# Reordering the per-tile step of a hand-synchronised attention and FFN kernel across the tensor, scalar, vector and GpSimd engines

A Trainium2 kernel in raw Bass, reviewed for correctness before it was run.

## The reference

~~~python
import numpy as np
import jax
import jax.numpy as jnp
def _softmax(x, axis=-1):
    return jax.nn.softmax(x, axis=axis)
def _gelu(x):
    return jax.nn.gelu(x, approximate=True)
def _silu(x):
    return jax.nn.silu(x)
def _sigmoid(x):
    return jax.nn.sigmoid(x)
def _layernorm(x, axis=-1, eps=1e-05):
    m = jnp.mean(x, axis=axis, keepdims=True)
    v = jnp.var(x, axis=axis, keepdims=True)
    return (x - m) / jnp.sqrt(v + eps)
def _scatter_add(tgt, idx, src, axis=0):
    return tgt.at[idx].add(src)
def _segment_sum(src, seg, n):
    return jax.ops.segment_sum(src, seg, n)
kernel_name = 'mk_adaln_d1_jaxref_r8_b7d60c'
def setup_inputs(seed: int=0):
    np.random.seed(seed)
    _w = jnp.asarray
    def _L0_attn_setup():
        import jax, jax.numpy as jnp
        import numpy as np
        B, T, HID = (1, 256, 256)
        H = 16
        D = HID // H
        EPS = 1e-05
        def _layer_norm(x, eps=1e-05):
            mu = jnp.mean(x, axis=-1, keepdims=True)
            var = jnp.mean((x - mu) ** 2, axis=-1, keepdims=True)
            return (x - mu) * jax.lax.rsqrt(var + eps)
        def _feature_map(x, gamma, beta):
            return _layer_norm(x * gamma + beta)
        key = jax.random.key(seed)
        ks = jax.random.split(key, 8)
        s = HID ** (-0.5)
        return {'hidden_states': jax.random.normal(ks[0], (B, T, HID), jnp.float32), 'Wq': jax.random.normal(ks[1], (HID, HID), jnp.float32) * s, 'Wk': jax.random.normal(ks[2], (HID, HID), jnp.float32) * s, 'Wv': jax.random.normal(ks[3], (HID, HID), jnp.float32) * s, 'Wo': jax.random.normal(ks[4], (HID, HID), jnp.float32) * s, 'gamma': 1.0 + 0.1 * jax.random.normal(ks[5], (D,), jnp.float32), 'beta': 0.1 * jax.random.normal(ks[6], (D,), jnp.float32)}
    _L0_attn_in = _L0_attn_setup()
    def _L0_ffn_setup():
        import jax, jax.numpy as jnp
        import numpy as np
        DIM_IN = 256
        DIM_HIDDEN = 1024
        key = jax.random.key(seed)
        k_x, k_g, k_u, k_d = jax.random.split(key, 4)
        s_in = 1.0 / np.sqrt(DIM_IN)
        s_hid = 1.0 / np.sqrt(DIM_HIDDEN)
        x = jax.random.normal(k_x, (4, 256, DIM_IN), dtype=jnp.float32)
        w_gate = jax.random.uniform(k_g, (DIM_HIDDEN, DIM_IN), jnp.float32, -s_in, s_in)
        w_up = jax.random.uniform(k_u, (DIM_HIDDEN, DIM_IN), jnp.float32, -s_in, s_in)
        w_down = jax.random.uniform(k_d, (DIM_IN, DIM_HIDDEN), jnp.float32, -s_hid, s_hid)
        return {'x': x, 'w_gate': w_gate, 'w_up': w_up, 'w_down': w_down}
    _L0_ffn_in = _L0_ffn_setup()
    _L0_c = _w((lambda *s: np.random.randn(*s).astype(np.float32) * 0.05)(4, 256))
    _L0_wmod = _w((lambda *s: np.random.randn(*s).astype(np.float32) * 0.05)(256, 6 * 256) * 256 ** (-0.5))
    _d = {'L0_attn_hidden_states': _L0_attn_in['hidden_states'], 'L0_attn_Wq': _L0_attn_in['Wq'], 'L0_attn_Wk': _L0_attn_in['Wk'], 'L0_attn_Wv': _L0_attn_in['Wv'], 'L0_attn_Wo': _L0_attn_in['Wo'], 'L0_attn_gamma': _L0_attn_in['gamma'], 'L0_attn_beta': _L0_attn_in['beta'], 'L0_ffn_w_gate': _L0_ffn_in['w_gate'], 'L0_ffn_w_up': _L0_ffn_in['w_up'], 'L0_ffn_w_down': _L0_ffn_in['w_down'], 'L0_c': _L0_c, 'L0_wmod': _L0_wmod}
    _x0 = _d['L0_attn_hidden_states']
    _d['L0_attn_hidden_states'] = jax.random.normal(jax.random.fold_in(jax.random.key(seed), 1), (4, 1024, 256), dtype=_x0.dtype)
    del _x0
    return _d
def reference(L0_attn_hidden_states, L0_attn_Wq, L0_attn_Wk, L0_attn_Wv, L0_attn_Wo, L0_attn_gamma, L0_attn_beta, L0_ffn_w_gate, L0_ffn_w_up, L0_ffn_w_down, L0_c, L0_wmod):
    def _L0_attn_ref(hidden_states, Wq, Wk, Wv, Wo, gamma, beta):
        import jax, jax.numpy as jnp
        import numpy as np
        B, T, HID = (1, 256, 256)
        H = 16
        D = HID // H
        EPS = 1e-05
        def _layer_norm(x, eps=1e-05):
            mu = jnp.mean(x, axis=-1, keepdims=True)
            var = jnp.mean((x - mu) ** 2, axis=-1, keepdims=True)
            return (x - mu) * jax.lax.rsqrt(var + eps)
        def _feature_map(x, gamma, beta):
            return _layer_norm(x * gamma + beta)
        b, t, _ = hidden_states.shape
        q = (hidden_states @ Wq.T).reshape(b, t, H, D)
        k = (hidden_states @ Wk.T).reshape(b, t, H, D)
        v = (hidden_states @ Wv.T).reshape(b, t, H, D)
        q = _feature_map(q, gamma, beta)
        k = _feature_map(k, gamma, beta)
        q = q * D ** (-0.5)
        attn = jnp.einsum('bqhd,bkhd->bhqk', q, k) ** 2
        mask = jnp.tril(jnp.ones((t, t), dtype=bool))
        attn = jnp.where(mask, attn, 0.0)
        o = jnp.einsum('bhqk,bkhd->bqhd', attn, v)
        z = jnp.sum(attn, axis=-1)
        o = o / (jnp.swapaxes(z, 1, 2)[..., None] + EPS)
        o = o.reshape(b, t, H * D)
        return o @ Wo.T
    def _L0_ffn_ref(x, w_gate, w_up, w_down):
        import jax, jax.numpy as jnp
        import numpy as np
        DIM_IN = 256
        DIM_HIDDEN = 1024
        gate = jnp.einsum('bsd,hd->bsh', x, w_gate)
        up = jnp.einsum('bsd,hd->bsh', x, w_up)
        gated = jax.nn.silu(gate) * up
        return jnp.einsum('bsh,dh->bsd', gated, w_down)
    x = L0_attn_hidden_states
    mod = (_silu(L0_c) @ L0_wmod).reshape(L0_c.shape[0], 6, 1, -1)
    sa, ca, ga, sb, cb, gb = (mod[:, 0], mod[:, 1], mod[:, 2], mod[:, 3], mod[:, 4], mod[:, 5])
    ga = (2 * (ga >= 0) - 1) * jnp.maximum(jnp.abs(ga), 0.25)
    gb = (2 * (gb >= 0) - 1) * jnp.maximum(jnp.abs(gb), 0.25)
    h = _layernorm(x, axis=-1) * (1 + ca) + sa
    x = x + ga * _L0_attn_ref(h, L0_attn_Wq, L0_attn_Wk, L0_attn_Wv, L0_attn_Wo, L0_attn_gamma, L0_attn_beta)
    h = _layernorm(x, axis=-1) * (1 + cb) + sb
    x = x + gb * _L0_ffn_ref(h, L0_ffn_w_gate, L0_ffn_w_up, L0_ffn_w_down)
    return x
_drawn_inputs = setup_inputs
def setup_inputs(seed=0):
    import zlib
    import numpy as np
    out = dict(_drawn_inputs(seed))
    spreads = {}
    factors = {}
    for name, (base, spread) in spreads.items():
        noise = np.random.default_rng([zlib.crc32(name.encode()), seed]).standard_normal(out[name].shape)
        drawn = base * np.exp(spread * noise) if base else spread * noise
        out[name] = jnp.asarray(drawn.astype(out[name].dtype))
    for name, factor in factors.items():
        out[name] = (out[name] * factor).astype(out[name].dtype)
    return out
~~~

## The kernel before

This version passed the check below.

Parts that the change does not touch are left out, as marked.

~~~python
import numpy as np
import concourse.bass as bass
from concourse import mybir
from concourse.alu_op_type import AluOpType as ALU
P = 128
BATCH, SEQ, HID = 4, 1024, 256
HEADS, D = 16, 16
FFN = 1024
LN_EPS = 1e-5
ATT_EPS = 1e-5
KT = HID // P
TILES = BATCH * SEQ // P
TPB = SEQ // P
R = D - 1
NF = R * (R + 1) // 2
PARTS = 3
DV = D + 1
PAIRS = HEADS // 2
HALF = HEADS // 2
MT = FFN // P
ST = 4
SUPERS = TILES // ST
# ... lines 23 to 51 left out
def wait(eng, sem, count):
    if isinstance(count, int) and count <= 0:
        return
    eng.wait_ge(sem, count)
def build(nc, x, w_q, w_k, w_v_t, w_o_t, gamma, beta, w_gate_t, w_up_t, w_down_t, c_t, w_mod, const32, const16, out):
# ... lines 57 to 59 left out
    ACT = mybir.ActivationFunctionType
    AX = mybir.AxisListType
    ctx = ExitStack()
    with ctx:
        def sb(name, shape, dt=F32):
            return ctx.enter_context(nc.sbuf_tensor(name, [P] + shape, dt))
        def ps(name, shape, dt=F32):
            return ctx.enter_context(nc.psum_tensor(name, [P] + shape, dt))
        def sem(name):
            return ctx.enter_context(nc.semaphore(name))
# ... lines 70 to 149 left out
        def _(sp):
# ... lines 151 to 157 left out
            for b in range(BATCH):
                sp.dma_start(xs[:, TPB * b:TPB * (b + 1), :],
                             x[SEQ * b:SEQ * (b + 1), :].rearrange("(t p) d -> p t d", p=P)).then_inc(ld_x if b else ld_x0, 16)
                if b == 0:
                    for i, w in enumerate((w_q, w_k, w_v_t, w_o_t)):
                        sp.dma_start(w_in[:, i, :, :], w.rearrange("(k p) n -> p k n", p=P)).then_inc(
                            ld_qk if i < 2 else ld_vo, 16)
                    sp.dma_start(wmod[:, :, 2 * HID:], mod[:, :, 2 * HID:]).then_inc(ld_mod2, 16)
            sp.wait_ge(pr["mods"], 2)
# ... lines 167 to 175 left out
        def split_product(out_ap, a_hi, a_lo, b_hi, b_lo, ktiles, first=True, last=True):
            mm = None
            for k in range(ktiles):
                for i, (a, b) in enumerate(((a_hi, b_hi), (a_lo, b_hi), (a_hi, b_lo))):
# ... lines 180 to 183 left out
        def _(pe):
# ... lines 185 to 206 left out
            def gate_rows():
# ... lines 208 to 210 left out
                for j, param in enumerate((2, 5)):
                    for b in range(BATCH):
                        dst = (big[1][:, b * HID:(b + 1) * HID] if j == 0 else
                               acc[:, b // 2, (b % 2) * HID:(b % 2 + 1) * HID])
                        for i in range(KT):
# ... lines 216 to 238 left out
            def o_transpose(n):
# ... lines 240 to 243 left out
                mm.then_inc(s["oTp"], 1)
            def o_project(n):
                pe.wait_ge(s["oT_hi"], n + 1)
                pe.wait_ge(s["oT_lo"], n + 1)
# ... lines 248 to 275 left out
                    for h in range(i * HALF, (i + 1) * HALF):
                        mm = by_parts(c2_h[:, h, :], fk_hi[:, h, :], fk_lo[:, h, :], lambda p: vp[:, b, h, p, :], True, True)
                mm.then_inc(s["sdp"], 1)
            def key_features(n, i):
                wait(pe, s[f"fqh{i}"], n)
                for j in range(PAIRS // 2):
                    mm = nc.tensor.matmul(big[i][:, j * 2 * P:(j + 1) * 2 * P], kT[:, i * PAIRS // 2 + j, :], uk,
                                          start=True, stop=True)
                mm.then_inc(s[f"fk{i}p"], 1)
            def scores(n, i):
                pe.wait_ge(s[f"fkh{i}"], n + 1)
                for h in range(HALF):
                    j, e = i * PAIRS // 2 + h // 2, 64 * (h % 2)
                    mm = nc.tensor.matmul(big[i][:, slot(h) * P:(slot(h) + 1) * P], kT[e:e + 64, j, :],
                                          qT[e:e + 64, j, :], start=True, stop=True)
                mm.then_inc(s[f"sc{i}p"], 1)
            def query_features(n, i):
                pe.wait_ge(s[f"at{i}"], n + 1)
                for e in range(2):
                    mm = nc.tensor.matmul(big[i][:, e * 512:(e + 1) * 512], uq[64 * e:64 * e + 64, :],
                                          qT[64 * e:64 * e + 64, i * PAIRS // 2:(i + 1) * PAIRS // 2, :],
                                          start=True, stop=True)
                mm.then_inc(s[f"fq{i}p"], 1)
            def step(n, b, front, back, back2):
                wait(pe, s["yg"], n - 2)
                for c, x16, part, done in ((c0, q16, "q_lo", "qTp"), (c1, k16, "k_lo", "kTp")):
                    pe.wait_ge(s[part], n + 1)
                    for j in range(PAIRS):
                        mm = nc.tensor.transpose(c[:, :].bitcast(F16)[:, j * P:(j + 1) * P],
                                                 x16[:, :, :, :].rearrange("p h r d -> p (h r d)")[:, j * P:(j + 1) * P],
                                                 ident16)
                    mm.then_inc(s[done], 1)
                pe.wait_ge(s["state"], n + 1)
                if back2:
                    o_transpose(n - 2)
                if front:
                    pe.wait_ge(s["qT"], n + 1)
                    x_transpose(n + 1)
                if isinstance(n, int) and n == 0:
                    pe.wait_ge(pr["g1"], 1)
                    pe.wait_ge(pr["modt"], 4)
                pe.wait_ge(s["kT"], n + 1)
                key_features(n, 0)
                key_features(n, 1)
                if front:
                    project_qk(n + 1, 1 - b)
                project_v(n, b)
                pe.wait_ge(s["qT"], n + 1)
                scores(n, 0)
                if back:
                    before(n - 1, 1 - b, 0)
                scores(n, 1)
                if back2:
                    o_project(n - 2)
                pe.wait_ge(s["vr1"], n + 1)
                nc.tensor.matmul(c2[:, 0:HEADS * DV], mix, state[:, :, :].rearrange("p h d -> p (h d)"),
                                 start=True, stop=True).then_inc(s["msp"], 1)
                if back:
                    before(n - 1, 1 - b, 1)
                query_features(n, 0)
                if not front:
                    h2_transpose(0)
                if back:
                    inside(n - 1, 1 - b, 0)
                query_features(n, 1)
                if back:
                    inside(n - 1, 1 - b, 1)
                if front:
                    state_part(n, b)
            wg = [w[:, 0, :].rearrange("p (k n) -> p k n", k=KT) for w in (wf_hi, wf_lo)]
            wu = [w[:, 1, :].rearrange("p (k n) -> p k n", k=KT) for w in (wf_hi, wf_lo)]
            wd = [w[:, 2, :].rearrange("p (m n) -> p m n", m=MT) for w in (wf_hi, wf_lo)]
            def h2_transpose(t):
                pe.wait_ge(fb["xn2"], t + 1)
                first = isinstance(t, int) and t == 0
                for k, c in enumerate((c0, c0 if first else c1)):
                    if first and k == 1:
                        pe.wait_ge(fb["h2"], 1)
                    for i in range(ST):
                        mm = nc.tensor.transpose(c[:, i * P:(i + 1) * P], xn2[:, i, k * P:(k + 1) * P], ident)
                    mm.then_inc(fb["hTp"], 1)
            def gate_up(t, m, buf):
                b = big[m % 2]
                if isinstance(t, int) and t == 0:
                    wait(pe, fb["g"], m - 1)
                else:
                    pe.wait_ge(fb["g"], t * MT + m - 1)
                cols = slice(m * P, (m + 1) * P)
                for w, o, done in ((wg, 0, "gate"), (wu, 512, "up")):
                    split_product(b[:, o:o + 512], lambda k: w[0][:, k, cols], lambda k: w[1][:, k, cols],
                                  lambda k: h2_hi[buf][:, k, :], lambda k: h2_lo[buf][:, k, :], KT).then_inc(fb[done], 1)
            def down(t, m):
                pe.wait_ge(fb["ghi"], t * MT + m + 1)
                pe.wait_ge(fb["glo"], t * MT + m + 1)
                if m == 0:
                    wait(pe, fb["yb"], t)
                for i in range(ST):
                    tok = slice(i * P, (i + 1) * P)
                    mm = split_product(acc[:, i // 2, (i % 2) * HID:(i % 2 + 1) * HID],
                                       lambda k: g_hi[:, m % 2, tok], lambda k: g_lo[:, m % 2, tok],
                                       lambda k: wd[0][:, m, :], lambda k: wd[1][:, m, :], 1,
                                       first=m == 0 and i % 2 == 0, last=m == MT - 1)
                if m == MT - 1:
                    mm.then_inc(fb["down"], 1)
                return mm
            def super_tile(t, buf, last):
                pe.wait_ge(fb["h2hi"], t + 1)
                pe.wait_ge(fb["h2lo"], t + 1)
                for m in range(MT):
                    gate_up(t, m, buf)
                    if m > 0:
                        down(t, m - 1)
                    else:
                        down(t - 1, MT - 1)
                    if m == 3 and not last:
                        h2_transpose(t + 1)
            x_transpose(0)
            pe.wait_ge(pr["wqkhi"], 1)
            pe.wait_ge(pr["wqklo"], 1)
            pe.wait_ge(pr["rows"], 3)
            pe.wait_ge(pr["sel"], 1)
            project_qk(0, 0)
# ... lines 398 to 416 left out
            gate_up(0, 0, 1)
            o_project(TILES - 2)
            pe.wait_ge(s["fqh1"], TILES)
            gate_up(0, 1, 1)
# ... lines 421 to 426 left out
            pe.wait_ge(s["yg"], TILES - 1)
            o_project(TILES - 1)
            down(0, 0).then_inc(fb["down0"], 1)
            down(0, 1)
            for m in range(3, MT):
                gate_up(0, m, 1)
                down(0, m - 1)
                if m == 3:
                    pe.wait_ge(s["yg"], TILES)
                    h2_transpose(1)
            with pe.Fori(0, SUPERS // 2 - 1) as u:
                super_tile(u * 2 + 1, 0, False)
# ... lines 439 to 442 left out
        def _(act):
# ... lines 444 to 472 left out
            def key_features(n, i):
# ... lines 474 to 478 left out
                nc.scalar.activation(flat(fk_hi, i, NF), src, ACT.Square).then_inc(s[f"fkh{i}"], 1)
            def query_features(n, i):
                src = big[i][:, :].rearrange("p (h n) -> p h n", h=HALF)
                act.wait_ge(s[f"fq{i}p"], n + 1)
# ... lines 483 to 485 left out
                nc.scalar.activation(flat(fq_hi, i), src, ACT.Square).then_inc(s[f"fqh{i}"], 1)
            def weights(n, i):
                act.wait_ge(s[f"sc{i}p"], n + 1)
                if isinstance(n, int) and n == 0:
                    act.wait_ge(pr["gfin"], 1)
                wait(act, s[f"atl{i}"], n)
                nc.scalar.activation(flat(at, i), big[i][:, :].rearrange("p (h n) -> p h n", h=HALF),
                                     ACT.Square).then_inc(s[f"at{i}"], 1)
            def weights_hi(n, i):
                act.wait_ge(s[f"am{i}"], n + 1)
                wait(act, s[f"intra{i}"], n)
                nc.scalar.activation(flat(at_hi, i), flat(at, i), ACT.Copy).then_inc(s[f"ath{i}"], 1)
            def modulate2(t):
                wait(act, fb["h2lo"], t)
                first = isinstance(t, int) and t == 0
                for k, c in enumerate((c0, c0 if first else c1)):
                    act.wait_ge(fb["hTp"], t * 2 + k + 1)
                    nc.scalar.activation(h2[:, k, :], c[:, :], ACT.Identity, scale=modt[:, 2, k, bass.ds(t * ST, 1)],
                                         bias=modt[:, 3, k, bass.ds(t * ST, 1)]).then_inc(fb["h2"], 1)
            def silu(t, m):
                act.wait_ge(fb["gate"], t * MT + m + 1)
                if isinstance(t, int) and t == 0:
                    wait(act, fb["g"], m - 1)
                else:
                    act.wait_ge(fb["g"], t * MT + m - 1)
                nc.scalar.activation(sg[:, m % 2, :], big[m % 2][:, 0:512], ACT.Silu).then_inc(fb["sg"], 1)
            def super_tile(t, last):
                for m in range(MT):
                    silu(t, m)
                    if m == 3 and not last:
                        modulate2(t + 1)
            def step(n, b, front, back, back2):
                act.wait_ge(s["kTp"], n + 1)
                nc.scalar.activation(kT[:, :, :].rearrange("p j n -> p (j n)"), c1[:, :].bitcast(F16),
                                     ACT.Copy).then_inc(s["kT"], 1)
                if back2:
                    o_hi(n - 2)
                if front:
                    modulate(n + 1)
                key_features(n, 0)
                key_features(n, 1)
                if front:
                    head_squares(n + 1)
                act.wait_ge(s["v"], n + 1)
                wait(act, s["intra1"], n - 1)
                wait(act, s["sdp"], n - 1)
                nc.scalar.activation(vp[:, b, :, 0, 0:D], c2[:, 0:HID].rearrange("p (h d) -> p h d", d=D),
                                     ACT.Copy).then_inc(s["v1"], 1)
                weights(n, 0)
                weights(n, 1)
                if front:
                    head_roots(n + 1)
                if not front:
                    roots(3, 0, TILES - ST)
                    modulate2(0)
                query_features(n, 0)
                query_features(n, 1)
                if not front:
                    o_hi(n - 1)
                weights_hi(n, 0)
                weights_hi(n, 1)
            roots(1, 0, TPB)
            act.wait_ge(pr["wqk"], 1)
            nc.scalar.activation(wqk_hi[:, :, :].rearrange("p k n -> p (k n)"), big[1][:, :], ACT.Copy).then_inc(pr["wqkhi"], 1)
            act.wait_ge(ld_vo, 32)
            nc.scalar.activation(wvo_hi[:, :, :, :], w_in[:, 2:4, :, :], ACT.Copy).then_inc(pr["wvohi"], 1)
            act.wait_ge(pr["modt"], 2)
            modulate(0)
            head_squares(0)
            head_roots(0)
            act.wait_ge(pr["wvolo"], 1)
            for j in range(2):
                if j == 1:
                    roots(2, TPB, TILES)
                act.wait_ge(pr["gates"], j + 1)
                src = big[1][:, :] if j == 0 else acc[:, :, :].rearrange("p a n -> p (a n)")
                nc.scalar.activation(gtmp[1][:, j * BATCH * HID:(j + 1) * BATCH * HID], src, ACT.Abs).then_inc(pr["gabs"], 1)
            for n in range(4):
                step(n, n % 2, True, n > 0, n > 1)
                if n < 3:
                    act.wait_ge(ld_ffn, 16 * (n + 1))
                    nc.scalar.activation(wf_hi[:, n, :], raw, ACT.Copy).then_inc(fb["wfh"], 1)
            with act.Fori(2, TILES // 2 - 1) as u:
                step(u * 2, 0, True, True, True)
                step(u * 2 + 1, 1, True, True, True)
            step(TILES - 2, 0, True, True, True)
            step(TILES - 1, 1, False, True, True)
            act.preload_act_table(ACT.Silu)
            act.wait_ge(s["fql0"], TILES)
            silu(0, 0)
            silu(0, 1)
            o_hi(TILES - 1)
            silu(0, 2)
            silu(0, 3)
            modulate2(1)
            silu(0, 4)
            act.preload_act_table(ACT.Sqrt)
            roots(4, TILES - ST, TILES)
            act.preload_act_table(ACT.Silu)
            for m in range(5, MT):
                silu(0, m)
            with act.Fori(0, SUPERS // 2 - 1) as u:
                super_tile(u * 2 + 1, False)
                super_tile(u * 2 + 2, False)
            super_tile(SUPERS - 1, True)
        @block.vector
        def _(dve):
            tt, ts, cp = nc.vector.tensor_tensor, nc.vector.tensor_scalar, nc.vector.tensor_copy
            nc.vector.memset(vp[:, :, :, :, :], 0.0).then_inc(pr["vp0"], 1)
# ... lines 595 to 606 left out
            dve.wait_ge(ld_small, 80)
            ts(gu, helmert, gam[:, 0:1], None, ALU.mult).then_inc(pr["gu"], 1)
            ts(bet_bc, ident, 0.0, bet[:, 0:1], ALU.mult, ALU.add).then_inc(pr["betbc"], 1)
            dve.wait_ge(pr["bias"], 1)
# ... lines 611 to 627 left out
            def modulation_rows(first, last):
                dve.wait_ge(pr["mods"], last // 2)
                for j in range(first, last):
                    src = big[0][:, j * KT * BATCH:(j + 1) * KT * BATCH].rearrange("p (k b) -> p k b", k=KT)
                    for k in range(KT):
                        a = ts(modt[:, j, k, :].rearrange("p (b t) -> p b t", b=BATCH),
                               src[:, k, :].unsqueeze(2).broadcast_to([P, BATCH, TPB]), 1.0 if j % 2 == 0 else 0.0, None,
                               ALU.add)
                    a.then_inc(pr["modt"], 1)
            def norms(time, first, last):
# ... lines 638 to 640 left out
                dve.wait_ge(nr["m"], time)
                ts(mu, d, 0.5, None, ALU.mult).then_inc(nr["mean"], 1)
                tt(a, v_e, v_o, ALU.add).then_inc(nr["v"], 1)
                dve.wait_ge(nr["mean"], time)
# ... lines 645 to 650 left out
                dve.wait_ge(nr["a"], time)
                ts(a, d, LN_EPS, None, ALU.add).then_inc(nr["ae"], 1)
                dve.wait_ge(nr["s"], time)
                nc.vector.reciprocal(d, b).then_inc(nr["y"], 1)
# ... lines 655 to 673 left out
            def head_sums(n):
# ... lines 675 to 677 left out
                ts(ra[:, :], rt[:, :], 1.0 / D, LN_EPS, ALU.mult, ALU.add).then_inc(s["ra"], 1)
            def head_norms(n, ms_of=None, b=0):
                part = [ms[:, b, i, :, :].rearrange("p h d -> p (h d)") for i in range(PARTS)]
                rest = ms_r[:, :, :].rearrange("p h d -> p (h d)")
                m = ms_of
                if n is not None:
                    dve.wait_ge(s["rs"], n + 1)
                    nc.vector.reciprocal(ry[:, :], rs[:, :]).then_inc(s["ry0"], 1)
                if m is not None:
                    dve.wait_ge(s["msp"], m + 1)
                    wait(dve, s["accp1"], m - 1)
                    ts(part[0], c2[:, 0:HEADS * DV], keep[:, bass.ds(m, 1)], None, ALU.mult).then_inc(s["ms1"], 1)
                if n is not None:
                    dve.wait_ge(s["ry0"], n + 1)
                    nc.vector.scalar_tensor_tensor(rt[:, :], ry[:, :], -0.5, ry[:, :], ALU.mult,
                                                   ALU.mult).then_inc(s["rt0"], 1)
                if m is not None:
                    dve.wait_ge(s["ms1"], m + 1)
                    dve.wait_ge(s["v3"], m + 1)
                    nc.vector.scalar_tensor_tensor(rest, c2[:, 0:HEADS * DV], keep[:, bass.ds(m, 1)], part[0],
                                                   ALU.mult, ALU.subtract).then_inc(s["msr"], 1)
                if n is not None:
                    dve.wait_ge(s["rt0"], n + 1)
                    tt(rt[:, :], rt[:, :], ra[:, :], ALU.mult).then_inc(s["rt1"], 1)
                if m is not None:
                    dve.wait_ge(s["msr"], m + 1)
                    cp(part[1], rest).then_inc(s["ms2"], 1)
                if n is not None:
                    dve.wait_ge(s["rt1"], n + 1)
                    nc.vector.scalar_tensor_tensor(rt[:, :], rt[:, :], 1.5, ry[:, :], ALU.add, ALU.mult).then_inc(s["ry"], 1)
                if m is not None:
                    dve.wait_ge(s["ms2"], m + 1)
                    tt(part[2], rest, part[1], ALU.subtract).then_inc(s["ms3"], 1)
                if n is not None:
                    dve.wait_ge(s["ry"], n + 1)
                    tt(qn[:, :, :], c0[:, :].rearrange("p (h d) -> p h d", d=D),
# ... lines 714 to 731 left out
            def normalize(n):
                dve.wait_ge(s["intra1"], n + 1)
                ts(den[:, :], acc_h[:, :, D], D * ATT_EPS, None, ALU.add).then_inc(s["den"], 1)
                dve.wait_ge(s["den"], n + 1)
                nc.vector.reciprocal(rden[:, :], den[:, :]).then_inc(s["rden"], 1)
# ... lines 737 to 743 left out
            def gate_y(n):
                dve.wait_ge(s["y"], n + 1)
                wait(dve, s["x1"], n)
                tt(yg[:, :], c1[:, 0:HID], gates[:, 0, bass.ds(n // TPB, 1), :].rearrange("p a d -> p (a d)"),
                   ALU.mult).then_inc(s["yg"], 1)
            def stats2(n):
                dve.wait_ge(s["x1"], n + 1)
                nc.vector.bn_stats(bn[:, bass.ds(n, 1), :].rearrange("p a d -> p (a d)"), row(n)).then_inc(s["bn2"], 1)
            def low(name, n, i, w=P):
                full, hi, lo = {"fk": (fk, fk_hi, fk_lo), "at": (at, at_hi, at_lo), "fq": (fq, fq_hi, fq_lo)}[name]
                hs = slice(i * HALF, (i + 1) * HALF)
                dve.wait_ge(s[f"{name}h{i}"], n + 1)
                tt(lo[:, hs, 0:w], full[:, hs, 0:w], hi[:, hs, 0:w], ALU.subtract).then_inc(s[f"{name}l{i}"], 1)
            def layer_norm2(t):
                wait(dve, fb["hTp"], t * 2)
                for i in range(ST):
                    a = ts(xn2[:, i, :], row(t * ST + i), mean[:, bass.ds(t * ST + i, 1)],
                           rstd[:, bass.ds(t * ST + i, 1)], ALU.subtract, ALU.mult)
                a.then_inc(fb["xn2"], 1)
            def split_h2(t, buf):
                dve.wait_ge(fb["h2"], t * 2 + 2)
                cp(h2_hi[buf], h2[:, :, :]).then_inc(fb["h2hi"], 1)
                dve.wait_ge(fb["h2hi"], t + 1)
                tt(h2_lo[buf], h2[:, :, :], h2_hi[buf].bitcast(F32), ALU.subtract).then_inc(fb["h2lo"], 1)
            def finish(t):
                dve.wait_ge(fb["down"], t + 1)
                wait(dve, fb["ob"], t)
                for i in range(ST):
                    a = tt(yb[:, i, :], acc[:, i // 2, (i % 2) * HID:(i % 2 + 1) * HID],
                           gates[:, 1, bass.ds(t // (TPB // ST), 1), :].rearrange("p a d -> p (a d)"), ALU.mult)
                a.then_inc(fb["yb"], 1)
            def gated(t, m):
                i = m % 2
                dve.wait_ge(fb["sg"], t * MT + m + 1)
                dve.wait_ge(fb["up"], t * MT + m + 1)
                tt(g[:, i, :], big[i][:, 512:1024], sg[:, i, :], ALU.mult).then_inc(fb["g"], 1)
                dve.wait_ge(fb["g"], t * MT + m + 1)
                cp(g_hi[:, i, :], g[:, i, :]).then_inc(fb["ghi"], 1)
                dve.wait_ge(fb["ghi"], t * MT + m + 1)
                tt(g_lo[:, i, :], g[:, i, :], g_hi[:, i, :].bitcast(F32), ALU.subtract).then_inc(fb["glo"], 1)
            def super_tile(t, buf, last):
                for m in range(MT):
                    gated(t, m)
                    if m == 0:
                        finish(t - 1)
                    if m == 1 and not last:
                        layer_norm2(t + 1)
                    if m == 4 and not last:
                        split_h2(t + 1, 1 - buf)
            def step(n, b, front, back, back2):
                dve.wait_ge(s["qTp"], n + 1)
                cp(qT[:, :, :].rearrange("p j n -> p (j n)"), c0[:, :].bitcast(F16)).then_inc(s["qT"], 1)
                if back:
                    low("at", n - 1, 0)
                if back2:
                    o_lo(n - 2)
                if front:
                    split_h(n + 1, 1 - b)
                if back:
                    low("at", n - 1, 1)
                low("fk", n, 0, NF)
                if front:
                    head_sums(n + 1)
                split_v(n, b)
                low("fk", n, 1, NF)
                if back2:
                    gate_y(n - 2)
                head_norms(n + 1 if front else None, n, b)
                if not front:
                    norms(3, 0, TILES - ST)
                    layer_norm2(0)
                    split_h2(0, 1)
                if front and not (isinstance(n, int) and n == TILES - 2):
                    layer_norm(n + 2)
                if back2:
                    stats2(n - 2)
                if back:
                    normalize(n - 1)
                if not front:
                    o_lo(n - 1)
                if front:
                    update_state(n)
            dve.wait_ge(pr["vp"], 1)
            dve.wait_ge(pr["fkpad"], 1)
            dve.wait_ge(pr["keep"], 1)
            dve.wait_ge(ld_x0, 16)
            stats(0, TPB)
            modulation_rows(0, 2)
            dve.wait_ge(pr["bn"], TPB)
            norms(1, 0, TPB)
            layer_norm(0)
            dve.wait_ge(pr["wqkhi"], 1)
            tt(wqk_lo[:, :, :].rearrange("p k n -> p (k n)"), big[1][:, :],
               wqk_hi[:, :, :].rearrange("p k n -> p (k n)").bitcast(F32), ALU.subtract).then_inc(pr["wqklo"], 1)
            split_h(0, 0)
            dve.wait_ge(pr["wvohi"], 1)
            tt(wvo_lo[:, :, :, :], w_in[:, 2:4, :, :], wvo_hi[:, :, :, :].bitcast(F32), ALU.subtract).then_inc(pr["wvolo"], 1)
            head_sums(0)
            head_norms(0)
            layer_norm(1)
            dve.wait_ge(ld_x, 16 * (BATCH - 1))
            stats(TPB, TILES)
            dve.wait_ge(pr["bn"], TILES)
            norms(2, TPB, TILES)
            modulation_rows(2, 4)
            for j in range(2):
                dve.wait_ge(pr["gabs"], j + 1)
                src = big[1][:, :] if j == 0 else acc[:, :, :].rearrange("p a n -> p (a n)")
                cols = slice(j * BATCH * HID, (j + 1) * BATCH * HID)
                a = ts(gtmp[0][:, cols], src, 0.0, 2.0, ALU.is_ge, ALU.mult)
            a.then_inc(pr["g1"], 1)
            b = ts(gtmp[1], gtmp[1], 0.25, None, ALU.max)
            b.then_inc(pr["g2"], 1)
            dve.wait_ge(pr["g1"], 1)
            dve.wait_ge(pr["g2"], 1)
            nc.vector.scalar_tensor_tensor(gates[:, :, :, :].rearrange("p j b n -> p (j b n)"), gtmp[0], -1.0,
                                           gtmp[1], ALU.add, ALU.mult).then_inc(pr["gfin"], 1)
            dve.wait_ge(pr["gfin"], 1)
            for n in range(4):
                step(n, n % 2, True, n > 0, n > 1)
            with dve.Fori(2, TILES // 2 - 1) as u:
                step(u * 2, 0, True, True, True)
                step(u * 2 + 1, 1, True, True, True)
            step(TILES - 2, 0, True, True, True)
            step(TILES - 1, 1, False, True, True)
            low("at", TILES - 1, 0)
            low("at", TILES - 1, 1)
            dve.wait_ge(s["fql1"], TILES)
            gate_y(TILES - 2)
            gated(0, 0)
            stats2(TILES - 2)
            gated(0, 1)
            normalize(TILES - 1)
            o_lo(TILES - 1)
            layer_norm2(1)
            gate_y(TILES - 1)
            dve.wait_ge(fb["down0"], 1)
            gated(0, 2)
            stats2(TILES - 1)
            gated(0, 3)
            gated(0, 4)
            split_h2(1, 0)
            norms(4, TILES - ST, TILES)
            for m in range(5, MT):
                gated(0, m)
            with dve.Fori(0, SUPERS // 2 - 1) as u:
                super_tile(u * 2 + 1, 0, False)
                super_tile(u * 2 + 2, 1, False)
            super_tile(SUPERS - 1, 0, True)
            finish(SUPERS - 1)
        @block.gpsimd
        def _(pool):
            nc.gpsimd.memset(tick[:, :], 0.0).then_inc(pr["tick"], 1)
            pool.wait_ge(pr["tick"], 1)
            def low_parts(n):
                pool.wait_ge(s["q_hi"], n + 1)
                nc.gpsimd.tensor_tensor(q16[:, :, 2:4, :], qn[:, 0:HEADS, :].unsqueeze(2).broadcast_to([P, HEADS, 2, D]),
                                        q16[:, :, 0:2, :], ALU.subtract).then_inc(s["q_lo"], 1)
                pool.wait_ge(s["k_hi"], n + 1)
                nc.gpsimd.tensor_tensor(k16[:, :, 1:4:2, :], qn[:, HEADS:, :].unsqueeze(2).broadcast_to([P, HEADS, 2, D]),
                                        k16[:, :, 0:4:2, :], ALU.subtract).then_inc(s["k_lo"], 1)
            def mask(n):
                for i in range(2):
                    a = at[:, i * HALF:(i + 1) * HALF, :]
                    pool.wait_ge(s[f"at{i}"], n + 1)
                    nc.gpsimd.tensor_tensor(tick[:, 2 + i:3 + i], tick[:, 0:1], tick[:, 1:2], ALU.add).then_inc(pr["tick"], 1)
                    nc.gpsimd.affine_select(out=a, in_=a, pattern=[[0, HALF], [1, P]], compare_op=ALU.is_ge, fill=0.0,
                                            base=0, channel_multiplier=-1).then_inc(s[f"am{i}"], 1)
            def residual(n):
                pool.wait_ge(s["yg"], n + 1)
                x1 = xs[:, bass.ds(n, 1), :].rearrange("p a d -> p (a d)")
                nc.gpsimd.tensor_tensor(x1, x1, yg[:, :], ALU.add).then_inc(s["x1"], 1)
            def third_v(n, b):
                pool.wait_ge(s["v2"], n + 1)
                nc.gpsimd.tensor_tensor(vp[:, b, :, 2, 0:D], v_r1, vp[:, b, :, 1, 0:D], ALU.subtract).then_inc(s["v3"], 1)
            def low_fq(n, i):
                pool.wait_ge(s[f"fqh{i}"], n + 1)
                hs = slice(i * HALF, (i + 1) * HALF)
                nc.gpsimd.tensor_tensor(fq_lo[:, hs, :], fq[:, hs, :], fq_hi[:, hs, :], ALU.subtract).then_inc(s[f"fql{i}"], 1)
            def step(n, b, front, back, back2):
                third_v(n, b)
                mask(n)
                if back2:
                    residual(n - 2)
                if front:
                    low_parts(n + 1)
                low_fq(n, 0)
                low_fq(n, 1)
            low_parts(0)
            for n in range(4):
                step(n, n % 2, True, n > 0, n > 1)
                if n < 3:
                    pool.wait_ge(fb["wfh"], n + 1)
                    nc.gpsimd.tensor_tensor(wf_lo[:, n, :], raw, wf_hi[:, n, :].bitcast(F32),
                                            ALU.subtract).then_inc(fb["wfl"], 1)
            with pool.Fori(2, TILES // 2 - 1) as u:
                step(u * 2, 0, True, True, True)
                step(u * 2 + 1, 1, True, True, True)
            step(TILES - 2, 0, True, True, True)
            step(TILES - 1, 1, False, True, True)
            residual(TILES - 2)
            residual(TILES - 1)
            def finish(t):
                pool.wait_ge(fb["yb"], t + 1)
                wait(pool, fb["stored"], t * 16)
                nc.gpsimd.tensor_tensor(ob[:, :, :], xs[:, bass.ds(t * ST, ST), :], yb[:, :, :], ALU.add).then_inc(fb["ob"], 1)
            finish(0)
            with pool.Fori(1, SUPERS) as t:
                finish(t)
def kernel(L0_attn_hidden_states, L0_attn_Wq, L0_attn_Wk, L0_attn_Wv, L0_attn_Wo, L0_attn_gamma, L0_attn_beta,
           L0_ffn_w_gate, L0_ffn_w_up, L0_ffn_w_down, L0_c, L0_wmod):
    import numpy as _np
    import concourse.bacc as _bacc
    from concourse.bass_utils import run_bass_kernel_spmd as _run
    const32, const16 = shape_constants()
    arrays = {
        "in_x": _np.asarray(L0_attn_hidden_states).reshape(BATCH * SEQ, HID),
        "in_wq": _np.asarray(L0_attn_Wq),
        "in_wk": _np.asarray(L0_attn_Wk),
        "in_wv_t": _np.asarray(L0_attn_Wv).T,
        "in_wo_t": _np.asarray(L0_attn_Wo).T,
        "in_gamma": _np.tile(_np.asarray(L0_attn_gamma), P // D).reshape(P, 1),
        "in_beta": _np.tile(_np.asarray(L0_attn_beta), P // D).reshape(P, 1),
        "in_wg_t": _np.asarray(L0_ffn_w_gate).T,
        "in_wu_t": _np.asarray(L0_ffn_w_up).T,
        "in_wd_t": _np.asarray(L0_ffn_w_down).T,
        "in_c_t": _np.asarray(L0_c).T,
        "in_wmod": _np.asarray(L0_wmod),
        "const32": const32,
        "const16": const16,
    }
    arrays = {k: _np.ascontiguousarray(a) for k, a in arrays.items()}
    nc = _bacc.Bacc("TRN2", target_bir_lowering=False, num_devices=1)
    args = [nc.dram_tensor(k, a.shape, mybir.dt.from_np(a.dtype), kind="ExternalInput").ap() for k, a in arrays.items()]
    out = nc.dram_tensor("out", (BATCH * SEQ, HID), mybir.dt.float32, kind="ExternalOutput").ap()
    build(nc, *args, out)
    r = _run(nc, [arrays], core_ids=[0])
    return r.results[0]["out"].reshape(BATCH, SEQ, HID)
~~~

## The change

The change reshuffles the steady-state attention step so that work feeding the next tile comes earlier in the TensorE, VectorE and GpSimd streams. On TensorE both query-feature matmuls move ahead of the previous tile's intra-chunk products, and the output projection of tile n-2 moves between the two halves of those products. VectorE does the head norms before gating `y`, and takes the second layer norm's statistics one step later, as `stats2(n - 3)`. GpSimd makes the low parts of q and k before adding the residual. In the last step the first FFN transpose and its roots move behind the attention work, and the epilogue gains one `stats2` call for the tile now left over.

~~~diff
--- before.py
+++ after.py
@@ -324,25 +324,25 @@
                 scores(n, 0)
                 if back:
                     before(n - 1, 1 - b, 0)
                 scores(n, 1)
-                if back2:
-                    o_project(n - 2)
+                query_features(n, 0)
                 pe.wait_ge(s["vr1"], n + 1)
                 nc.tensor.matmul(c2[:, 0:HEADS * DV], mix, state[:, :, :].rearrange("p h d -> p (h d)"),
                                  start=True, stop=True).then_inc(s["msp"], 1)
                 if back:
                     before(n - 1, 1 - b, 1)
-                query_features(n, 0)
-                if not front:
-                    h2_transpose(0)
+                query_features(n, 1)
                 if back:
                     inside(n - 1, 1 - b, 0)
-                query_features(n, 1)
+                if back2:
+                    o_project(n - 2)
                 if back:
                     inside(n - 1, 1 - b, 1)
                 if front:
                     state_part(n, b)
+                else:
+                    h2_transpose(0)
             wg = [w[:, 0, :].rearrange("p (k n) -> p k n", k=KT) for w in (wf_hi, wf_lo)]
             wu = [w[:, 1, :].rearrange("p (k n) -> p k n", k=KT) for w in (wf_hi, wf_lo)]
             wd = [w[:, 2, :].rearrange("p (m n) -> p m n", m=MT) for w in (wf_hi, wf_lo)]
             def h2_transpose(t):
@@ -534,13 +534,13 @@
                 weights(n, 0)
                 weights(n, 1)
                 if front:
                     head_roots(n + 1)
+                query_features(n, 0)
+                query_features(n, 1)
                 if not front:
                     roots(3, 0, TILES - ST)
                     modulate2(0)
-                query_features(n, 0)
-                query_features(n, 1)
                 if not front:
                     o_hi(n - 1)
                 weights_hi(n, 0)
                 weights_hi(n, 1)
@@ -800,24 +800,24 @@
                 if front:
                     split_h(n + 1, 1 - b)
                 if back:
                     low("at", n - 1, 1)
+                if not isinstance(n, int) or n > 2:
+                    stats2(n - 3)
                 low("fk", n, 0, NF)
                 if front:
                     head_sums(n + 1)
                 split_v(n, b)
                 low("fk", n, 1, NF)
+                head_norms(n + 1 if front else None, n, b)
                 if back2:
                     gate_y(n - 2)
-                head_norms(n + 1 if front else None, n, b)
                 if not front:
                     norms(3, 0, TILES - ST)
                     layer_norm2(0)
                     split_h2(0, 1)
                 if front and not (isinstance(n, int) and n == TILES - 2):
                     layer_norm(n + 2)
-                if back2:
-                    stats2(n - 2)
                 if back:
                     normalize(n - 1)
                 if not front:
                     o_lo(n - 1)
@@ -869,8 +869,9 @@
             low("at", TILES - 1, 0)
             low("at", TILES - 1, 1)
             dve.wait_ge(s["fql1"], TILES)
             gate_y(TILES - 2)
+            stats2(TILES - 3)
             gated(0, 0)
             stats2(TILES - 2)
             gated(0, 1)
             normalize(TILES - 1)
@@ -922,12 +923,12 @@
                 nc.gpsimd.tensor_tensor(fq_lo[:, hs, :], fq[:, hs, :], fq_hi[:, hs, :], ALU.subtract).then_inc(s[f"fql{i}"], 1)
             def step(n, b, front, back, back2):
                 third_v(n, b)
                 mask(n)
+                if front:
+                    low_parts(n + 1)
                 if back2:
                     residual(n - 2)
-                if front:
-                    low_parts(n + 1)
                 low_fq(n, 0)
                 low_fq(n, 1)
             low_parts(0)
             for n in range(4):
~~~

## The check

The check is the build for the chip, then a run in the instruction-level simulator with its race detector on. The run must end, and the outputs must be finite and agree with the reference within bounds. The ways it can end:

A. it passes
B. a data race: two accesses to the same memory (SBUF, PSUM or DRAM) that nothing orders, a PSUM bank conflict among them
C. a semaphore race: a wait that different increments can meet, or an increment or clear that is not ordered with a wait and can change what the wait sees
D. deadlock or hang: instructions wait on each other for ever, whether the build finds the cycle, the simulator stops, or the run times out
E. NaN or inf turns up in an output or on the way
F. wrong values: finite, but they differ from the reference by more than the check allows
G. a read of memory that was never written or still holds another tile's data, or an access out of bounds
H. the build refuses the kernel: no space, an operand or instruction that the hardware rules do not allow, or a check of the builder such as low-precision accumulation
I. the chip stops the program with an error

## The review, before the run

The arithmetic is unchanged and no semaphore is added. The risks are a wait cycle, an ordering that held only through the old program order, and a lost or doubled `stats2`.

**Statistics count.** `stats2(n - 3)` runs for n = 3 (tile 0), for n = 4..29 in the loop (tiles 1..26), and for n = 30 and 31 (tiles 27 and 28). The epilogue runs 29, 30 and 31, so every tile is covered once. When `norms(3, 0, TILES - ST)` runs in step 31, tiles 0..28 are done, which is 29 increments of `bn2`, as before. `norms(4, ...)` still follows all 32. The smallest loop index is 4 - 3 = 1, so no slice is negative.

**`x1` and `yg`.** In step n `stats2(n - 3)` waits for `x1` >= n-2. That is `residual(n - 3)`, issued in Pool step n-1 behind `low_parts(n)`, whose inputs come from DVE step n-1. `gate_y(n - 2)` still waits for `x1` >= n-2 before it rewrites `yg`.

**Bank c1.** `o_project(n - 2)` runs after PE has waited for `kT`, so ACT has finished with c1. `gate_y(n - 2)` waits for `y`. PE step n+1 opens with `wait(pe, s["yg"], n - 2)`, there yg >= n-1, before the k transposes. In the tail, `o_project(TILES - 2)` needs `oT_lo` from `o_lo(30)`. DVE issues that after `gate_y(29)`, so the bank is free.

**DVE against PE.** `head_norms` now precedes `gate_y`, and the `mix` matmul now precedes `o_project`. The two streams agree: `msp` comes before `y`. Nothing PE needs before `o_project(n - 2)` lies behind `gate_y(n - 2)` on DVE. `vr1`, `oT_lo` and the low parts of `at` all come earlier in that step.

**fq buffers.** `low_fq` waits only on `fqh{i}`; for the reuse of `fq_lo`, PE order is enough. `query_features(n, 0)` still follows `before(n - 1, 1 - b, 0)`, and `query_features(n, 1)` follows `before(n - 1, 1 - b, 1)`. Each half is therefore consumed before it is rewritten. This assumes `before` touches only its own half, as `accp1` and the matching half loop in `state_part` suggest.

**big banks.** Each `query_features` still waits on `at{i}`, so ACT has read the scores. The next `key_features` waits on `fqh{i}`.

**acc and c2.** The relative order stays before 0, mix, before 1, inside 0, inside 1, state part. Only c1, `big` and, in the last step, c0 matmuls move between or past them, in other banks, so accumulation flags are undisturbed.

**at_hi.** `weights_hi(n, i)` waits for `intra{i}` >= n. Both inside halves run in PE step n and need `ath` and `atl` of n-1.

**Pool order.** `low_parts(n + 1)` waits on `q_hi` and `k_hi` from `head_norms`, and `residual(n - 2)` waits on `gate_y`. That is the new DVE order.

**Last step, the place that deserves the least trust.** PE runs qf0, mix, before 1, qf1, inside 0, `o_project(29)`, inside 1, `h2_transpose(0)`. ACT runs both query features, `roots(3)`, `modulate2(0)`, `o_hi(30)`. DVE runs `head_norms`, `gate_y(29)`, `norms(3)`, `layer_norm2(0)`, `split_h2(0, 1)`, `normalize(30)`, `o_lo(30)`.

`h2_transpose(0)` needs `xn2`, which needs `roots(3)`. That sits behind query features PE has already fed. `gate_y(29)` needs `o_project(29)`, which precedes the transpose. `normalize(30)` needs inside 1, also earlier. `o_hi(30)` needs the tail's `o_transpose`, after `normalize(30)`. There is no cycle.

The transpose writes c0, which DVE's `qT` copy has released. FFN scratch writes move no earlier relative to attention reads, so possible hidden aliases become safer.

**Remaining doubt.** Waits inside the omitted `before`, `inside`, `norms` and tail lines cannot be read. None of the moves appears to weaken what they could rely on.

A 89%, B 4%, C 1%, D 3%, E 0.5%, F 1%, G 0.5%, H 1%, I 0%.

Forecast: A

## The result

The version passed the check.

## An earlier try

An earlier version of this change deadlocked:

~~~text
DeadlockException: Deadlock detected!
simulate(): machine quiescent with 30 timeline(s) still parked — deadlock:
  core 0 I-2581: parked on DeviceAcquire { device: Engine { engine: PE, component: WAIT_STAGE }, role: OTHER, parts: DeviceParts { mask: 65535, mode: 0 } }
  core 0 I-2581: parked on SemWait { wait: SyncWait { sync_type: semaphore, id: 230, ant_name: Some("f_xn2"), wait_mode: sem_ge_imm, wait_value: Some(1), wait_reg: None }, receive_overhead_ns: 29 }
  core 0 I-2582: parked on DeviceAcquire { device: Engine { engine: PE, component: WAIT_STAGE }, role: OTHER, parts: DeviceParts { mask: 65535, mode: 0 } }
  core 0 I-2583: parked on DeviceAcquire { device: Engine { engine: PE, component: WAIT_STAGE }, role: OTHER, parts: DeviceParts { mask: 65535, mode: 0 } }
  core 0 I-2584: parked on DeviceAcquire { device: Engine { engine: PE, component: WAIT_STAGE }, role: OTHER, parts: DeviceParts { mask: 65535, mode: 0 } }
  core 0 I-2586: parked on DeviceAcquire { device: Engine { engine: PE, component: WAIT_STAGE }, role: OTHER, parts: DeviceParts { mask: 65535, mode: 0 } }
[cut]
~~~

From that version to this one:

~~~diff
--- before.py
+++ after.py
@@ -326,28 +326,28 @@
                     before(n - 1, 1 - b, 0)
                 scores(n, 1)
                 query_features(n, 0)
                 pe.wait_ge(s["vr1"], n + 1)
                 nc.tensor.matmul(c2[:, 0:HEADS * DV], mix, state[:, :, :].rearrange("p h d -> p (h d)"),
                                  start=True, stop=True).then_inc(s["msp"], 1)
                 if back:
                     before(n - 1, 1 - b, 1)
                 query_features(n, 1)
-                if not front:
-                    h2_transpose(0)
                 if back:
                     inside(n - 1, 1 - b, 0)
                 if back2:
                     o_project(n - 2)
                 if back:
                     inside(n - 1, 1 - b, 1)
                 if front:
                     state_part(n, b)
+                else:
+                    h2_transpose(0)
             wg = [w[:, 0, :].rearrange("p (k n) -> p k n", k=KT) for w in (wf_hi, wf_lo)]
             wu = [w[:, 1, :].rearrange("p (k n) -> p k n", k=KT) for w in (wf_hi, wf_lo)]
             wd = [w[:, 2, :].rearrange("p (m n) -> p m n", m=MT) for w in (wf_hi, wf_lo)]
             def h2_transpose(t):
                 pe.wait_ge(fb["xn2"], t + 1)
                 first = isinstance(t, int) and t == 0
                 for k, c in enumerate((c0, c0 if first else c1)):
                     if first and k == 1:
                         pe.wait_ge(fb["h2"], 1)
@@ -529,23 +529,23 @@
                 act.wait_ge(s["v"], n + 1)
                 wait(act, s["intra1"], n - 1)
                 wait(act, s["sdp"], n - 1)
                 nc.scalar.activation(vp[:, b, :, 0, 0:D], c2[:, 0:HID].rearrange("p (h d) -> p h d", d=D),
                                      ACT.Copy).then_inc(s["v1"], 1)
                 weights(n, 0)
                 weights(n, 1)
                 if front:
                     head_roots(n + 1)
+                query_features(n, 0)
+                query_features(n, 1)
                 if not front:
                     roots(3, 0, TILES - ST)
                     modulate2(0)
-                query_features(n, 0)
-                query_features(n, 1)
                 if not front:
                     o_hi(n - 1)
                 weights_hi(n, 0)
                 weights_hi(n, 1)
             roots(1, 0, TPB)
             act.wait_ge(pr["wqk"], 1)
             nc.scalar.activation(wqk_hi[:, :, :].rearrange("p k n -> p (k n)"), big[1][:, :], ACT.Copy).then_inc(pr["wqkhi"], 1)
             act.wait_ge(ld_vo, 32)
             nc.scalar.activation(wvo_hi[:, :, :, :], w_in[:, 2:4, :, :], ACT.Copy).then_inc(pr["wvohi"], 1)
~~~

## Which parts matter

Each of these was run through the same check:

- the change without its part at lines 328 to 329 (from `if back2:`) of the kernel before: deadlocked ("DeadlockException: Deadlock detected! / simulate(): machine quiescent with 26 timeline(s) still parked — deadlock: /   core 0 I-348: parked on SemWait { wait: SyncWait { sync_type: semaphore, id: 180, ant_name: Some("s_kT"), wait_mode: sem_ge_imm, wait_value: Some(2), wait_reg: None }, receive_overhead_ns: 12 }")
- the change without its part at lines 335 to 345 (from `query_features(n, 0)`) of the kernel before: failed with a data race ("PsumBankConflict: PSUM bank conflict (core 0): Activation READ(big0) and the earlier PE WRITE(big0) both use PSUM bank 0, partitions 0-31, and nothing orders them: the earlier instruction is PE instruction #109 and engine Activation is only synchronized with PE instructions through #107. Two engines may not access one 2048-byte PSUM bank within the same 32-partition quadrant at the same time, reads included and whether or not their bytes overlap (here partitions 0-127 on PE and 0-127 on Activation): the bank is one single-ported RAM per partition and the")
- the change without its part at lines 538 to 542 (from `if not front:`) of the kernel before: passed the check

## Why

**The last step on PE decides.** With n = 31 and `front` false, PE now runs `inside(n - 1, 1 - b, 0)`, `o_project(n - 2)`, `inside(n - 1, 1 - b, 1)` and then, under `else:`, `h2_transpose(0)`. DVE runs `gate_y(n - 2)` before `norms(3, 0, TILES - ST)` and `layer_norm2(0)`. `gate_y(29)` waits on `s["y"]` for the result in c1, which `o_project(29)` produces. `layer_norm2(0)` raises `fb["xn2"]`, on which the transpose waits. PE therefore supplies the projection before it asks for `xn2`.

**The earlier try shows the slip.** It had the same DVE stream, since the diff between the two touches only PE and ACT. On PE it placed `h2_transpose(0)` ahead of `o_project(n - 2)`. PE stood at `pe.wait_ge(fb["xn2"], t + 1)`, which matches the park on "f_xn2" at value 1. The message is cut before any DVE line, but by its printed order DVE stood at `gate_y(29)`, in front of the `layer_norm2(0)` that raises it. `gate_y(29)` waited for an `o_project(29)` that lay behind the parked transpose.

**The ACT move is not what cures it.** The change without lines 538 to 542 equals the earlier try with only the PE correction, and it passed. Moving `roots(3, 0, TILES - ST)` behind the query features is therefore not needed for this check. The ACT move without the PE move was not run; by the DVE and PE order above the cycle would remain.

**One write of `big` per wait.** `query_features(n, i)` waits for `at{i}`, which says that ACT has read the scores. That covers one rewrite only. Without the part at lines 335 to 345, PE calls `query_features(n, 0)` twice and never calls `o_project(n - 2)` in the step. The second call finds `at0` already met and writes `big[0]` while ACT may be reading the first result, hence the bank conflict on big0. The report's #107 and #109 fit n = 0 if only matmuls are counted: second matmul of the first call, the `mix` matmul, first matmul of the second call.

**One call per increment.** Without the part at lines 328 to 329, the step has no `query_features(n, 0)` and two `o_project(n - 2)`. `fq0p` is never raised, so ACT halts in its step 0 at `act.wait_ge(s[f"fq{i}p"], n + 1)`. The next `kT` copy lies behind that on ACT, which fits the park on "s_kT" at 2, PE's wait in step 1.

**Statistics.** `stats2(n - 3)` covers tile 0 at n = 3, tiles 1 to 26 in the loop (n = 4 to 29), and tiles 27 and 28 at n = 30 and 31. The tail does 29, 30 and 31. `norms(3, ...)` still finds 29 tiles done and needs 28. Dropping the tail's `stats2(TILES - 3)` would leave tile 29 without its second layer norm's statistics before `norms(4, TILES - ST, TILES)`; not run.

**What is not settled.** Both failing runs changed the number of `query_features` calls, so neither tests the position of `o_project` alone. The DVE and Pool moves were not run separately. By the printed waits, keeping `gate_y` before `head_norms`, or `residual` before `low_parts`, closes no cycle and may delay work. The waits inside `before`, `inside` and `norms` are left out above; for these the pass speaks only as a whole.

## On a chip

No chip run is shown. The pass rests on the build, the simulator's run and its race detector, and the Trainium skill's ScalarE page on activation LUTs says that an ACTIVATE whose function is missing from the active table set gives wrong results without a fault, which the compiler back end normally prevents by placing a load before every activation that needs one. The last step now runs its squares before `roots(3, 0, TILES - ST)`, so the placement of table loads there is worth confirming on hardware.

## The review in hindsight

The review was right, and one step decided it: "`gate_y(29)` needs `o_project(29)`, which precedes the transpose." That is the order the earlier try had reversed, and the review placed it in the section it trusted least. It wrote out the PE, ACT and DVE streams of the last step and compared them before ruling out a cycle.

Its check of the `big` banks, "Each `query_features` still waits on `at{i}`, so ACT has read the scores", is sound because `query_features` writes each half once per step, after the scores. The run with a doubled call shows that the argument depends on that count, which the review did not state. It also noted that `roots(3)` sits behind query features PE has already fed. That is true, but the run without the ACT move shows that nothing hangs on it.

The review left the waits inside `before`, `inside` and `norms` open, as the print allowed.

## What to carry to other kernels

When work moves within hand-synchronised engine streams, write out the last, irregular step of every engine side by side. For each wait, find the increment and ask what stands in front of it on its own engine: here a transpose placed ahead of the projection held back the projection that its own input depended on. Count calls as well as positions, because a wait that guards a PSUM bank covers one rewrite; a second write passes the same wait, and a missing call leaves its reader parked. A run with part of a move left out may change how many calls there are, so read what it really executes before drawing a conclusion about order.
